# A change to a kernel

A Trainium2 kernel in raw Bass. Each change is traced through the code before it is run; then its result is given, and at the end why.

## The inputs

From the reference program:

~~~python
kernel_name = 'mk_gps_d1_gnn_r32_90b7ad'
~~~

The reference program's inputs, by name, type and shape:

~~~text
x: float32 [3125, 256]
src: int32 [50000]
dst: int32 [50000]
L0_gnn_W1: float32 [256, 512]
L0_gnn_b1: float32 [512]
L0_gnn_g1: float32 [512]
L0_gnn_bt1: float32 [512]
L0_gnn_W2: float32 [512, 256]
L0_gnn_b2: float32 [256]
L0_gnn_g2: float32 [256]
L0_gnn_bt2: float32 [256]
L0_gnn_eps_gin: float32 []
L0_mix_Wq: float32 [4, 256, 256]
L0_mix_Wk: float32 [4, 256, 256]
L0_mix_Wv: float32 [4, 256, 256]
L0_mix_Wo: float32 [4, 256, 256]
L0_mix_bo: float32 [4, 256]
L0_mix_ln1_g: float32 [4, 256]
L0_mix_ln1_b: float32 [4, 256]
L0_mix_W1: float32 [4, 256, 1024]
L0_mix_b1: float32 [4, 1024]
L0_mix_W2: float32 [4, 1024, 256]
L0_mix_b2: float32 [4, 256]
L0_mix_ln2_g: float32 [4, 256]
L0_mix_ln2_b: float32 [4, 256]
L0_ffn_router_w: float32 [8, 256]
L0_ffn_w1: float32 [8, 256, 256]
L0_ffn_b1: float32 [8, 256]
L0_ffn_w2: float32 [8, 256, 256]
L0_ffn_b2: float32 [8, 256]
~~~

## The kernel

This version passes the check below. Parts that the changes do not touch are left out, as marked.

~~~python
from contextlib import ExitStack
import concourse.bass as bass
from concourse import mybir
F32 = mybir.dt.float32
F16 = mybir.dt.float16
I32 = mybir.dt.int32
U32 = mybir.dt.uint32
ALU = mybir.AluOpType
ACT = mybir.ActivationFunctionType
AX = mybir.AxisListType.X
ds = bass.ds
N, D, L, E = 3125, 256, 4, 8
P = 128
TT = 125
TG = 5
GT = TT * TG
NG = N // GT
NT = N // TT
KC = D // P
FF = 4 * D
FC = FF // P
HEADS, DH = 8, 32
SCALE = DH ** -0.25
# ... lines 24 to 28 left out
RING = 12
NPAIR = RING // 2
assert L * NG * RING >= NEG_
GF = 2 * D
GC = GF // P
W_UP = 64.0
K_UP = 256.0
C_DOWN = 1.0 / (W_UP * K_UP)
PARTS = ((0, 375), (375, 250))
PAIRS = ((0, 250), (250, 250), (500, 125))
PASSES = ((0, 0), (0, 1), (1, 0))
# ... lines 40 to 46 stand in the diff
        def sb(name, shape, dt):
            return ctx.enter_context(nc.sbuf_tensor(name, shape, dt))
        def sem(name):
            return ctx.enter_context(nc.semaphore(name))
        X = sb("X", [TT, NT * D], F32)
        Z = sb("Z", [TT, (NT + 1) * D], F32)
# ... lines 53 to 56 left out
        wb32 = sb("WBs", [P, WB], F32)[:, :]
        hid32 = sb("HID", [P, FC * GT], F32)[:, :]
        WBs = wb32.bitcast(F16).rearrange("p (s n) -> p s n", s=2)
        HID = hid32.bitcast(F16).rearrange("p (s c n) -> p s c n", s=2, c=FC)
        H1 = sb("H1", [TT, TG, D], F32)
# ... lines 62 to 65 left out
        STB = sb("STB", [P, WBS], F32)
        BIAS = sb("BIAS", [2 * L, 2 * D], F16)
        SEL = sb("SEL", [2 * L, L, TT], F16)
        PRM = sb("PRM", [P, NPRM], F32)
        PR0 = sb("PR0", [P, 2 * KC], F32)
        IDF = sb("IDF", [P, P], F32)
# ... lines 72 to 77 left out
        KMX = sb("KMX", [P, KC, NG], F32)
        KM = sb("KM", [P, KC], F32)
        NKB = sb("NKB", [P, KC], F32)
        KSUM = sb("KSUM", [P, KC, NG], F32)
        RKS = sb("RKS", [P, 2, KC], F32)
# ... lines 83 to 89 stand in the diff
        KE = hid32[:, 0:KC * GT].rearrange("p (c n) -> p c n", c=KC)
        KT = hid32[:TT, KC * GT:KC * GT + 2 * TG * P].bitcast(F16).rearrange(
            "p (s m j c) -> p s m j c", s=2, m=KC, j=TG)
        XIN = QS
        DSTI, DSTF = KV[:TT, 0:ER].bitcast(I32), KV[:TT, ER:2 * ER]
        JUNK = KV[:TT, 2 * ER:2 * ER + NT * ER].rearrange("p (t n) -> p t n", t=NT)
        ONES = hid32[:, 2800:2800 + P]
        CNT = sb("CNT", [TT, NT + 1], F32)
# ... lines 98 to 113 left out
        IOTA = sb("IOTA", [P, TT], F16)
        IDXR = sb("IDXR", [P, RING, 4], I32)
        LOC = sb("LOC", [P, RING, 2], F32)
        OH = sb("OH", [P, RING, 2, TT], F16)
        GAT = KV[:, 0:RING * 2 * D].bitcast(F16).rearrange("p (r c n) -> p r c n", r=RING, c=2)
        GPR = sb("GPR", [P, 3 * GC + 3 * KC], F32)
        GW1 = wb32[:, 0:KC * GF]
        TH = KV[:, 0:GC * N].rearrange("p (c n) -> p c n", c=GC)
        ZT = hid32[:, 0:KC * GT].rearrange("p (c n) -> p c n", c=KC)
# ... lines 123 to 125 left out
        BVE = sb("BVE", [P, 4, GC], F32)
# ... lines 127 to 137 left out
        RM = Z[:, 2000:2000 + 6 * NT].rearrange("p (k t) -> p k t", k=6)
        R8 = sb("R8", [TT, E], F32)
        R8I = sb("R8I", [TT, E], I32)
        CB = Z[:, 9 * NT * E:10 * NT * E].rearrange("p (t e) -> p t e", e=E)
        CBG = wb32[:TT, 3560:3560 + TG * E]
        CT = wb32[:E, 2670:2670 + GT]
        XHL = QN[:, :, :].bitcast(F16)
# ... lines 145 to 150 stand in the diff
                self.MV = sb(f"MV{k}", [TT, TG, 2], F32)
                self.VE = sb(f"VE{k}", [TT, TG], F32)
                self.RS = sb(f"RS{k}", [TT, TG], F32)
                self.MR = sb(f"MR{k}", [TT, TG], F32)
# ... lines 155 to 160 left out
                self.lo = sem(f"ln{k}_lo")
        UX, U1, U2, U3 = Unit("x"), Unit("1"), Unit("2"), Unit("3")
        names = """list_step bn_step x_loaded x_used xn_hl_hi xn_hl_lo xn_stored z_init consts consts0 prm0_loaded prm_loaded wa_loaded wa_used wa_split wb_loaded wb_used wb_split k_mm k_evac k_max v_hi q_max qv_mm qv_evac q_exp q_sum q_rinv q_norm q_turned q_hi q_lo kmax_all k_bias ke ke_turned kt_hi kt_lo ctx_zero ctx_mm ctx_acc ctx_lo m_mm m_lo ao_mm ao_evac f1_mm g_hi g_lo f2_mm f2_evac eps_ready out_stored xhl_free held dst_loaded cnt cnt_mm g_list list_ready consts1 bias_step oh_loc oh_done agg_mm agg_add gw_loaded zs z_turned zt t_mm t_evac t_stat bn_mv bn_b xhl_loaded xhl_used th_relu th_hi th_lo y_mm y_evac y_stat r_relu r_turned x1 x_in_loaded x_in_used x_plus mw_loaded mw_used mw_split rw_lo x_tok log_mm log rt comb cbg cb_turned ct cb_mm cb_add e1_mm eg_hi eg_lo e2_mm e_out""".split()
        S = {n: sem(n) for n in names}
# ... lines 165 to 167 left out
        def hold(engine, semaphore, value):
            engine.wait_ge(semaphore, value)
            engine.sem_inc(S["held"], 1)
# ... lines 171 to 175 left out
        def _(sp):
# ... lines 177 to 179 left out
            sp.dma_start(BSF, a["bias"]).then_inc(S["prm0_loaded"], 16)
# ... lines 181 to 194 left out
            def edges_of(n):
                for r in range(RING):
                    start = sp.value_load(LROW[0:1, ds(n * RING + r, 1)], min_val=0, max_val=EDGES)
                    sp.wait_ge(S["agg_mm"], n * RING + r + 1)
                    sp.wait_ge(S["oh_loc"], n * RING + r + 1)
# ... lines 200 to 213 stand in the diff
                        .then_inc(S["wa_loaded"], 16)
                with sp.Fori(0, NG - 1) as g:
                    next_wa(l, g)
                    edges_of(l * NG + g + 1)
                next_wa(l, NG - 1)
            sp.wait_ge(S["f2_evac"], L * NG * TG + 1)
# ... lines 220 to 299 left out
                pool.tensor_scalar(STB[:, :], STB[:, :], W_UP, 0.0, ALU.mult, ALU.add).then_inc(S["wb_split"], 1)
# ... lines 301 to 385 left out
        def _(pe):
            pe.sem_inc(S["q_turned"], 1)
            pe.sem_inc(S["ke_turned"], 2)
            pe.sem_inc(S["ctx_mm"], 2)
# ... lines 390 to 393 left out
            pe.sem_inc(S["agg_mm"], RING)
            for U in (U1, U2, U3):
                pe.sem_inc(U.turned, 1)
            def turn(U, u, H, free, pairs=(0, 1, 2)):
                for i in pairs:
                    off, w = PAIRS[i]
                    pe.wait_ge(U.h, u * TG + (2 * i + 2 if i < 2 else TG))
                    if i in free:
                        pe.wait_ge(*free[i])
                    for t in range(w // TT):
                        for c in range(KC):
                            last = pe.transpose(PT[:, i % 2, c * 250 + t * TT:c * 250 + (t + 1) * TT],
                                                H[:, 2 * i + t, c * P:(c + 1) * P], IDF[:TT, :TT])
                    last.then_inc(U.turned, 1)
            def mm3(out, lhs, rhs, chunks, more=False):
                for k in range(chunks):
                    for s, (x, y) in enumerate(PASSES):
                        last = pe.matmul(out, lhs(x, k), rhs(y, k), start=(k == 0 and s == 0),
# ... lines 412 to 418 stand in the diff
            pe.wait_ge(S["g_list"], 6)
            pe.matmul(TM[:, 1, :], ONES, DIAG.rearrange("p w h n -> p (w h n)"), start=True, stop=True).then_inc(S["cnt_mm"], 1)
            pe.wait_ge(S["list_ready"], 3)
            def bias(out, l, w):
                return pe.matmul(out, SEL[:, ds(l, 1), :].rearrange("p a c -> p (a c)"), BIAS[:, w * D:(w + 1) * D],
                                 start=False, stop=True)
            def k_product(l, g, n):
                pe.wait_ge(U1.lo, 3 * n + 4)
                pe.wait_ge(S["k_evac"], 4 * n + 1)
                for m in range(KC):
                    for p, (off, w) in enumerate(PARTS):
# ... lines 430 to 443 stand in the diff
                    for t in range(w // TT):
                        for c in range(KC):
                            last = pe.transpose(PT[:, i % 2, c * 250 + t * TT:c * 250 + (t + 1) * TT],
                                                QN[:, 2 * i + t, c * P:(c + 1) * P], IDF[:TT, :TT])
                    last.then_inc(S["q_turned"], 1)
            def attention_out(l, g, n, first, second):
                for j in range(TG):
                    if j == 0:
                        pe.wait_ge(*first)
                        pe.wait_ge(S["q_lo"], 3 * n + 4)
# ... lines 454 to 459 left out
                    bias(TM[:TT, j % 2, :D], l, 0).then_inc(S["ao_mm"], 1)
            def aggregate(n, u, free):
                pe.wait_ge(S["oh_done"], n * RING + 2 * u + 2)
                pe.wait_ge(*free)
                for h in range(2):
                    r = 2 * u + h
                    pe.wait_ge(gathered[u], 64 * n + 64)
                    for c in range(2):
                        for s in range(2):
                            last = pe.matmul(TM[:TT, u % 2, h * D:(h + 1) * D], OH[:, r, c, :], GAT[:, r, c, s * D:(s + 1) * D],
# ... lines 470 to 483 left out
            def ff2(l, n, j, free=None):
# ... lines 485 to 488 left out
                elif j > 1:
                    pe.wait_ge(S["f2_evac"], n * TG + j)
                mm3(TM[:TT, j % 2, :D], lambda x, k: HID[:, x, k, j * TT:(j + 1) * TT],
                    lambda y, k: WBs[:, y, W20 + k * D:W20 + (k + 1) * D], FC, more=True)
                bias(TM[:TT, j % 2, :D], l, 1).then_inc(S["f2_mm"], 1)
            def step(l, g, n, free, before, after):
# ... lines 495 to 506 left out
                if after:
                    turn(U2, n + 1, H2, {0: (U1.lo, 3 * (n + NG) + 1), 2: (U2.lo, 3 * (n + 1) + 2)}, (0, 1))
                ff2(l, n, 3)
                if after:
                    turn(U2, n + 1, H2, {0: (U1.lo, 3 * (n + NG) + 1), 2: (U2.lo, 3 * (n + 1) + 2)}, (2,))
                ff2(l, n, 4)
            with pe.Fori(0, L) as l:
                pe.wait_ge(S["wa_split"], 3 * (l * NG + NG))
# ... lines 515 to 545 stand in the diff
                        last = pe.matmul(FFP[:, 0, m * D:(m + 1) * D], CTX[:, x, m, :],
                                         WAs[:, y, WO0 + m * D:WO0 + (m + 1) * D], start=(s == 0), stop=(s == 2))
                last.then_inc(S["m_mm"], 1)
                pe.wait_ge(S["m_lo"], 6 * l + 6)
                pe.wait_ge(S["wb_split"], 3 * (l * NG + NG))
                n0 = l * NG
                attention_out(l, 0, n0, (S["ctx_acc"], (n0 + NG) * KC + 1), (S["ctx_acc"], (n0 + NG) * KC + 2))
                turn(U2, n0, H2, {0: (U1.lo, 3 * (n0 + NG) + 1), 2: (U2.lo, 3 * n0 + 2)})
                step(l, 0, n0, (S["ao_evac"], (n0 + 1) * TG + 1), False, True)
                with pe.Fori(1, NG - 1) as g:
                    n = l * NG + g
# ... lines 557 to 563 stand in the diff
                    pe.wait_ge(S["zs"], g + 1)
                    pe.wait_ge(S["zt"], 3 * g + 1 + (1 if i == 2 else 0))
                    for t in range(w // TT):
                        for c in range(KC):
                            last = pe.transpose(PT[:, i % 2, c * 250 + t * TT:c * 250 + (t + 1) * TT],
                                                H1[:, 2 * i + t, c * P:(c + 1) * P], IDF[:TT, :TT])
                    last.then_inc(S["z_turned"], 1)
                pe.wait_ge(S["zt"], 3 * g + 4)
                for m in range(GC):
                    for p, (off, w) in enumerate(PARTS):
                        pe.wait_ge(S["t_evac"], 8 * g + 2 * m + p + 1)
                        for k in range(KC):
                            last = pe.matmul(FFP[:, 2 * (m % 2) + p, :w], GW1[:, k * GF + m * P:k * GF + (m + 1) * P],
                                             ZT[:, k, off:off + w], start=(k == 0), stop=(k == KC - 1))
                        last.then_inc(S["t_mm"], 1)
            pe.wait_ge(S["wa_split"], 3 * (L + 1) * NG)
            with pe.Fori(0, NG) as g:
                pe.wait_ge(S["th_lo"], g * GC + GC)
                pe.wait_ge(S["xhl_loaded"], 16 * g + 16)
                for m in range(KC):
                    for p, (off, w) in enumerate(PARTS):
# ... lines 585 to 590 left out
                        tiles = range(off // TT, (off + w) // TT)
                        for j in tiles:
                            for s in range(2):
                                last = pe.matmul(FFP[:, 2 * m + p, j * TT - off:(j + 1) * TT - off],
# ... lines 595 to 597 left out
            with pe.Fori(0, NG) as g:
                pe.wait_ge(S["r_relu"], KC * (g + 1))
                for j in range(TG):
                    if j != 1:
                        pe.wait_ge(S["x1"], g * TG + (j if j else 1))
                    for c in range(KC):
                        last = pe.transpose(TM[:TT, j % 2, c * P:(c + 1) * P], ZT[:, c, j * TT:(j + 1) * TT], IDF[:, :])
# ... lines 605 to 628 left out
            with pe.Fori(0, NG) as g:
                with pe.Fori(0, E // 2) as h:
                    for q in range(2):
                        e, x = h * 2 + q, g * E + h * 2 + q
                        for m in range(KC):
                            pe.wait_ge(S["eg_lo"], 4 * x + 2 * m + 2)
                            for p, (off, w) in enumerate(PARTS):
                                mm3(FFP[:, 2 * m + p, :w],
                                    lambda s, k: MW[:, s, ds(e * (4 * D) + (k * D + m * P), P)],
                                    lambda s, k: ft(s, k, g * GT + off, w), KC).then_inc(S["e1_mm"], 1)
# ... lines 639 to 647 left out
        def _(act):
            act.sem_inc(S["k_evac"], 1)
            def split_hi(stage, loaded, W, w, split, i, g):
                act.wait_ge(loaded, 16 * i + 16)
                act.activation(W[:, 0, ds(g * w, w)], stage[:, :], ACT.Copy, scale=W_UP).then_inc(split, 1)
            def split_hi_a(i, g):
                split_hi(STA, S["wa_loaded"], WAs, WAS, S["wa_split"], i, g)
            def ln_hi(U, u, g, scale, bias):
                for i, (off, w) in enumerate(PAIRS):
                    act.wait_ge(U.turned, 3 * u + i + 2)
                    for c in range(KC):
                        ps = PT[:, i % 2, c * 250:c * 250 + w]
                        act.activation(ft(0, c, g * GT + off, w), ps, ACT.Identity,
                                       bias=bias[:, c:c + 1], scale=scale[:, c:c + 1]).then_inc(U.hi, 1)
                        act.activation(ps, ps, ACT.Identity,
                                       bias=bias[:, c:c + 1], scale=scale[:, c:c + 1]).then_inc(U.hi, 1)
# ... lines 664 to 670 stand in the diff
                        act.wait_ge(S["xhl_free"], g + 1)
# ... lines 672 to 681 stand in the diff
                                   ACT.Copy, scale=W_UP).then_inc(S["q_hi"], 1)
            def phase_a(l, g, n, with_q):
                for m in range(KC):
                    for p, (off, w) in enumerate(PARTS):
                        act.wait_ge(S["k_mm"], 4 * n + 2 * m + p + 1)
# ... lines 687 to 704 stand in the diff
                        ps = FFP[:, 2 * (m % 2) + p, :w]
                        act.wait_ge(S["f1_mm"], 16 * n + 2 * m + p + 1)
                        act.activation(HID[:, 0, m, off:off + w], ps, ACT.Gelu, bias=PRM[:, 8 + m:9 + m],
                                       scale=1 / W_UP).then_inc(S["g_hi"], 1)
                        act.activation(ps, ps, ACT.Gelu, bias=PRM[:, 8 + m:9 + m],
                                       scale=1 / W_UP).then_inc(S["g_hi"], 1)
# ... lines 711 to 735 stand in the diff
                ln_hi(U2, n0 + 1, 1, PRM[:, 4:6], PRM[:, 6:8])
                split_hi_a(n0 + NG, 0)
                with act.Fori(1, NG - 1) as g:
                    n = l * NG + g
                    gelu(n)
                    ln_hi(U1, n + NG - 1, g - 1, PRM[:, 0:2], PRM[:, 2:4])
                    ln_hi(U2, n + 1, g + 1, PRM[:, 4:6], PRM[:, 6:8])
                    split_hi_a(n + NG, g)
# ... lines 744 to 750 stand in the diff
            act.sem_inc(S["ct"], 1)
            act.wait_ge(S["gw_loaded"], 80)
            with act.Fori(0, NG) as g:
                for i, (off, w) in enumerate(PAIRS):
                    act.wait_ge(S["z_turned"], 3 * g + i + 2)
                    act.activation(ZT[:, :, off:off + w],
                                   PT[:, i % 2, 0:500].rearrange("p (c w) -> p c w", c=KC)[:, :, :w],
                                   ACT.Copy).then_inc(S["zt"], 1)
                for m in range(GC):
                    for p, (off, w) in enumerate(PARTS):
                        act.wait_ge(S["t_mm"], 8 * g + 2 * m + p + 1)
                        act.activation(TH[:, m, ds(g * GT + off, w)], FFP[:, 2 * (m % 2) + p, :w], ACT.Identity,
                                       bias=GPR[:, m:m + 1]).then_inc(S["t_evac"], 1)
            act.wait_ge(S["bn_b"], 1)
            with act.Fori(0, NG) as g:
                for m in range(GC):
                    act.activation(TH[:, m, ds(g * GT, GT)], TH[:, m, ds(g * GT, GT)], ACT.Relu,
                                   bias=BVE[:, 3, m:m + 1], scale=BVE[:, 2, m:m + 1]).then_inc(S["th_relu"], 1)
                hold(act, S["y_mm"], 4 * g + 1)
                for m in range(GC):
                    hold(act, S["th_relu"], g * GC + m + 1)
                    act.activation(HID[:, 0, m, :], TH[:, m, ds(g * GT, GT)], ACT.Copy).then_inc(S["th_hi"], 1)
                for m in range(KC):
                    for p, (off, w) in enumerate(PARTS):
                        act.wait_ge(S["y_mm"], 4 * g + 2 * m + p + 2)
                        act.activation(Y[:, m, ds(g * GT + off, w)], FFP[:, 2 * m + p, :w], ACT.Identity,
                                       bias=GPR[:, 3 * GC + m:3 * GC + m + 1], scale=1 / W_UP).then_inc(S["y_evac"], 1)
            act.wait_ge(S["bn_b"], 2)
            with act.Fori(0, NG) as g:
                act.wait_ge(S["r_turned"], g * TG + 1)
                for c in range(KC):
                    act.activation(ZT[:, c, :], Y[:, c, ds(g * GT, GT)], ACT.Relu, bias=BVE[:, 3, c:c + 1],
                                   scale=BVE[:, 2, c:c + 1]).then_inc(S["r_relu"], 1)
# ... lines 784 to 796 left out
            with act.Fori(0, NG) as g:
                with act.Fori(0, E // 2) as h:
                    for q in range(2):
                        e, x = h * 2 + q, g * E + h * 2 + q
                        for m in range(KC):
                            for p, (off, w) in enumerate(PARTS):
                                ps = FFP[:, 2 * m + p, :w]
                                hold(act, S["e1_mm"], 4 * x + 2 * m + p + 1)
                                act.activation(HID[:, 0, 2 * q + m, off:off + w], ps, ACT.Gelu,
                                               bias=EB1[:, ds(e * KC + m, 1)], scale=1 / W_UP).then_inc(S["eg_hi"], 1)
                                act.activation(ps, ps, ACT.Gelu, bias=EB1[:, ds(e * KC + m, 1)],
                                               scale=1 / W_UP).then_inc(S["eg_hi"], 1)
        @block.vector
        def _(v):
# ... lines 811 to 813 left out
            v.sem_inc(U1.lo, 1)
            v.sem_inc(U2.lo, 1)
            v.sem_inc(U3.lo, 1)
            v.sem_inc(S["oh_loc"], RING)
            v.sem_inc(S["agg_add"], 1)
# ... lines 819 to 827 left out
            def norm(U, u, src, dst):
                v.wait_ge(U.scales, 3 * u + 3)
                for j in range(TG):
                    v.tensor_scalar(dst(j), src(j), U.RS[:, j:j + 1], U.MR[:, j:j + 1], ALU.mult,
                                    ALU.subtract).then_inc(U.h, 1)
            def ln_lo(U, u, g):
                for i, (off, w) in enumerate(PAIRS):
                    v.wait_ge(U.hi, 12 * u + 4 * (i + 1))
# ... lines 836 to 842 stand in the diff
                norm(UX, g, lambda j: XIN[:, j, :], tile)
                v.wait_ge(UX.h, (g + 1) * TG)
                v.sem_inc(S["x_used"], 1)
                for j in range(TG):
                    v.wait_ge(S["xn_hl_hi"], g * TG + j + 1)
                    last = v.tensor_tensor(XHL[:, j, D:2 * D], tile(j), XHL[:, j, 0:D], ALU.subtract)
                last.then_inc(S["xn_hl_lo"], 1)
# ... lines 850 to 856 stand in the diff
            for t in range(1, NT):
                v.tensor_scalar(JUNK[:, t, :], DSTF, float(t * TT), 0.0, ALU.is_lt, ALU.add,
                                accum_out=CNT[:, t:t + 1]).then_inc(S["cnt"], 1)
            v.wait_ge(S["cnt_mm"], 1)
            v.tensor_copy(SEG[:, :], TM[:, 0, 0:NT + 1]).then_inc(S["list_step"], 1)
            v.wait_ge(S["list_step"], 2)
            v.tensor_tensor(GRF[:, 0, 0:NT], SEG[:, 1:NT + 1], SEG[:, 0:NT], ALU.subtract).then_inc(S["list_step"], 1)
            v.wait_ge(S["list_step"], 3)
            v.tensor_scalar(GRI[:, :], GRF[:, 0, 0:NT], 1 / EG, 255 / 512, ALU.mult, ALU.add).then_inc(S["list_step"], 1)
            v.wait_ge(S["list_step"], 4)
            v.tensor_copy(GRF[:, 1, 0:NT], GRI[:, :]).then_inc(S["list_step"], 1)
# ... lines 868 to 876 left out
            v.tensor_tensor(GRF[:, 0, 0:NT], GRF[:, 3, 1:NT + 1], GRF[:, 3, 0:NT], ALU.subtract).then_inc(S["list_step"], 1)
            v.wait_ge(S["consts"], 10)
            v.tensor_scalar(KIDX[:, 1, :], KIDX[:, 0, :], float(EG), None, ALU.mult).then_inc(S["list_step"], 1)
# ... lines 880 to 906 left out
            v.tensor_scalar(BSR, BSR, EVEN[:, 1:2], None, ALU.mult).then_inc(S["bias_step"], 1)
            v.wait_ge(S["bias_step"], 6)
            v.scalar_tensor_tensor(BIAS[:, :], BSH, EVEN[:, 0:1], BSR, ALU.mult, ALU.add).then_inc(S["g_list"], 1)
            v.wait_ge(S["cnt_mm"], 2)
            v.tensor_copy(LROW[0:1, :], TM[0:1, 1, :]).then_inc(S["list_ready"], 1)
            v.tensor_scalar(TBF[:, :], TM[:, 1, 256:512], float(TT), None, ALU.mult).then_inc(S["list_ready"], 1)
# ... lines 913 to 915 left out
            def one_hot(n, u):
                hold(v, idx_loaded[u], 32 * n + 32)
                for r in (2 * u, 2 * u + 1):
                    v.tensor_scalar(LOC[:, r, :], IDXR[:, r, :].rearrange("p (c w) -> p w c", w=2)[:, 1, :],
                                    TBF[:, ds(n * RING + r, 1)], None, ALU.subtract).then_inc(S["oh_loc"], 1)
                v.wait_ge(S["agg_mm"], n * RING + 2 * u + 2)
                for r in (2 * u, 2 * u + 1):
                    v.wait_ge(S["oh_loc"], (n + 1) * RING + r + 1)
                    for c in range(2):
                        last = v.tensor_scalar(OH[:, r, c, :], IOTA[:, :], LOC[:, r, c:c + 1], None, ALU.is_equal)
                    last.then_inc(S["oh_done"], 1)
            def sums(n, u):
                for h in range(2):
                    r = 2 * u + h
                    tile = v.value_load(LROW[0:1, ds(256 + (n * RING + r), 1)], min_val=0, max_val=NT)
                    z = Z[:, ds(tile * D, D)]
# ... lines 932 to 939 stand in the diff
                                           FT[:, 0, :, ds(g * GT + off, w)], ALU.mult, ALU.subtract)\
# ... lines 941 to 947 stand in the diff
                v.wait_ge(S["q_norm"], n * TG + 1)
                for j in range(TG + 1):
                    if j < TG:
                        q = TM[:TT, j % 2, 0:D].rearrange("p (h c) -> p h c", h=HEADS)
                        v.wait_ge(S["v_hi"], n * TG + j + 1)
                        v.tensor_reduce(QMX[:, j, :], q, AX, ALU.max).then_inc(S["q_max"], 1)
                        v.tensor_tensor(V[:, 1, ds(g * (TG * D) + j * D, D)], TM[:TT, j % 2, D:2 * D],
                                        V[:, 0, ds(g * (TG * D) + j * D, D)], ALU.subtract)
                        v.wait_ge(S["q_max"], n * TG + j + 1)
# ... lines 957 to 962 stand in the diff
                                        AX, ALU.add).then_inc(S["q_sum"], 1)
                        v.wait_ge(S["q_sum"], n * TG + j)
                        v.reciprocal(RINV[:, j - 1, :], QSUM[:, j - 1, :]).then_inc(S["q_rinv"], 1)
            A_S, F_S = 1 / (W_UP * W_UP), 1 / W_UP
            def residual(n, g, done, scale, evac, j):
                x = X[:, ds(g * (TG * D) + j * D, D)]
                v.wait_ge(done, n * TG + j + 1)
                v.scalar_tensor_tensor(x, TM[:TT, j % 2, :D], scale, x, ALU.mult, ALU.add).then_inc(evac, 1)
# ... lines 971 to 980 left out
            def ln_lo_pair(U, u, g, i):
                off, w = PAIRS[i]
                v.wait_ge(U.hi, 12 * u + 4 * (i + 1))
                v.tensor_tensor(FT[:, 1, :, ds(g * GT + off, w)],
                                PT[:, i % 2, 0:500].rearrange("p (c w) -> p c w", c=KC)[:, :, :w],
                                FT[:, 0, :, ds(g * GT + off, w)], ALU.subtract).then_inc(U.lo, 1)
# ... lines 987 to 991 left out
            def step(g, n, before, after):
# ... lines 993 to 995 left out
                st1 = lambda j: tile_stats(U1, n + NG, g, S["f2_evac"], n, j)
# ... lines 997 to 1041 left out
                out(4)
                st1(3)
                st1(4)
                moments(U1, n + NG)
# ... lines 1046 to 1051 stand in the diff
                v.wait_ge(S["k_max"], n0 + NG)
                v.tensor_reduce(KM[:, :], KMX[:, :, :], AX, ALU.max).then_inc(S["kmax_all"], 1)
                v.memset(CTXA[:, :, :], 0.0).then_inc(S["ctx_zero"], 1)
# ... lines 1055 to 1073 stand in the diff
                v.wait_ge(S["ctx_lo"], 3 * l + 1)
# ... lines 1075 to 1093 stand in the diff
                    tile_stats(U2, n0, 0, S["ao_evac"], n0, j)
                moments(U2, n0)
                normalise(U2, n0, 0, H2)
                ln_lo(U2, n0, 0)
                for u in range(NPAIR):
                    one_hot(n0, u)
                step(0, n0, False, True)
                with v.Fori(1, NG - 1) as g:
                    step(g, l * NG + g, True, True)
# ... lines 1103 to 1109 stand in the diff
                v.tensor_copy(H1[:, :, :], Z[:, ds(g * (TG * D), TG * D)].rearrange("p (j d) -> p j d", j=TG)).then_inc(S["zs"], 1)
                for m in range(GC):
                    for p, (off, w) in enumerate(PARTS):
                        hold(v, S["t_evac"], 8 * g + 2 * m + p + 5)
                        v.bn_stats(BST[:, m, ds(g * 12 + p * 6, 6)], TH[:, m, ds(g * GT + off, w)]).then_inc(S["t_stat"], 1)
# ... lines 1115 to 1119 left out
            with v.Fori(0, NG) as g:
# ... lines 1121 to 1124 left out
                for m in range(KC):
                    for p, (off, w) in enumerate(PARTS):
                        hold(v, S["y_evac"], 4 * g + 2 * m + p + 5)
                        v.bn_stats(BST[:, m, ds(g * 12 + p * 6, 6)], Y[:, m, ds(g * GT + off, w)]).then_inc(S["y_stat"], 1)
# ... lines 1129 to 1210 left out
            with v.Fori(0, NG) as g:
                with v.Fori(0, E // 2) as h:
# ... lines 1213 to 1219 left out
                    for q in range(2):
                        e, x = h * 2 + q, g * E + h * 2 + q
                        for j in range(TG):
# ... lines 1223 to 1225 left out
                            v.scalar_tensor_tensor(xt_, TM[:TT, j % 2, :D],
                                                   CB[:, :, :].rearrange("p t e -> p (t e)")[:, ds(g * (TG * E) + e + j * E, 1)],
                                                   xt_, ALU.mult, ALU.add).then_inc(S["e_out"], 1)
_SHAPES = {}
def kernel(**inputs):
# ... lines 1231 to 1238 left out
    def pad(w, n):
        return np.concatenate([w, np.zeros((*w.shape[:-1], n - w.shape[-1]), w.dtype)], -1)
    wa = pad(np.concatenate([cols(np.concatenate([i["L0_mix_Wq"], i["L0_mix_Wv"]], -1)), cols(i["L0_mix_Wk"]),
                             cols(i["L0_mix_Wo"])], -1), WA)
    wa = np.concatenate([wa, pad(cols(i["L0_gnn_W2"]), WA)[None]], 0)
    wb = pad(np.concatenate([cols(i["L0_mix_W1"]), cols(i["L0_mix_W2"])], -1), WB)
    def vec(b):
# ... lines 1246 to 1252 stand in the diff
        "prm": prm,
        "bias": np.repeat(np.concatenate([i["L0_mix_bo"], i["L0_mix_b2"]], -1), 2, axis=0),
        "eps": i["L0_gnn_eps_gin"].reshape(1, 1),
        "wa": wa.reshape(L + 1, P, NG, WAS),
        "wb": wb.reshape(L, P, NG, WBS),
# ... lines 1258 to 1276 left out
~~~

## The check

Each version is built for the chip and then run in the instruction-level simulator with its race detector on. The run must end, and the outputs must be finite and agree with the reference within bounds. A version can fail by a data race, a semaphore race, a deadlock, NaN or inf, wrong values, a read of memory that it has not written, or a refusal by the build. The simulator fills memory that was never written with NaN and refuses most reads of bytes that still belong to an earlier tile.

## Change 1, to the kernel above

~~~diff
--- before.py
+++ after.py
@@ -40,7 +40,7 @@
 QV0, K0, WO0, WA = 0, KC * 2 * D, KC * 3 * D, 2050
 W10, W20, WB = 0, KC * FF, 4100
 WAS, WBS = WA // NG, WB // NG
-NPRM = 16
+NPRM = 20
 def build(nc, a, stop=""):
     ctx = ExitStack()
     with ctx:
@@ -83,7 +83,6 @@
         CTXA = hid32[:, 3500:3500 + KC * P].rearrange("p (c n) -> p c n", c=KC)
         CTXM = hid32[:, 3200:3200 + KC * P].rearrange("p (c n) -> p c n", c=KC)
         CTX = hid32[:, 4000:4000 + KC * P].bitcast(F16).rearrange("p (s c n) -> p s c n", s=2, c=KC)
-        MF = hid32[:, 2600:2600 + KC * D].rearrange("p (c n) -> p c n", c=KC)
         M = sb("M", [P, 2, KC, D], F16)
         KR = KV[:, 0:KC * N].rearrange("p (c n) -> p c n", c=KC)
         V = KV[:TT, KC * N:KC * N + NT * D].bitcast(F16).rearrange("p (s n) -> p s n", s=2)
@@ -145,6 +144,8 @@
         FFP = ctx.enter_context(nc.psum_tensor("FFP", [P, 4, 512], F32))
         PT = ctx.enter_context(nc.psum_tensor("PT", [P, 2, 512], F32))
         TM = ctx.enter_context(nc.psum_tensor("TM", [P, 2, 512], F32))
+        KTP = [b.rearrange("p b c -> p (b c)")[:TT, :TG * P].rearrange("p (j c) -> p j c", j=TG)
+               for b in (PT[:, :, :], FFP[:, 0:2, :])]
         class Unit:
             def __init__(self, k):
                 self.ST = sb(f"ST{k}", [TT, TG, 6], F32)
@@ -200,14 +201,14 @@
                     sp.dma_start(IDXR[:, r, :], a["edges"][ds(start, EG), :].rearrange("(p c) w -> p (c w)", c=2))\
                         .then_inc(idx_loaded[r // 2], 16)
             with sp.Fori(0, L) as l:
-                sp.wait_ge(U1.lo, 15 * l + 16)
+                sp.wait_ge(U1.lo, 15 * l + 13)
                 sp.dma_start(PRM[:, :], a["prm"][ds(l, 1)].rearrange("a p c -> p (a c)"))\
                     .then_inc(S["prm_loaded"], 16)
-                edges_of(l * NG)
                 with sp.Fori(0, NG) as g:
                     sp.wait_ge(S["wb_used"], l * NG + g + 1)
                     sp.dma_start(STB[:, :], a["wb"][ds(l, 1), :, ds(g, 1), :].rearrange("b p a c -> p (b a c)"))\
                         .then_inc(S["wb_loaded"], 16)
+                edges_of(l * NG)
                 def next_wa(l, g):
                     sp.wait_ge(S["wa_used"], l * NG + g + NG + 1)
                     sp.dma_start(STA[:, :], a["wa"][ds(l + 1, 1), :, ds(g, 1), :].rearrange("b p a c -> p (b a c)"))\
@@ -412,7 +413,7 @@
                                          stop=(not more and k == chunks - 1 and s == len(PASSES) - 1))
                 return last
             pe.wait_ge(S["consts"], 10)
-            with pe.Fori(0, NG) as g:
+            with pe.Fori(0, NG - 1) as g:
                 turn(U1, g, H1, {0: (U1.lo, g * 3 + 1), 2: (U1.lo, g * 3 + 2)})
             pe.wait_ge(S["cnt"], NT - 1)
             pe.matmul(TM[:, 0, 0:NT + 1], ONES[:TT], CNT[:, :], start=True, stop=True).then_inc(S["cnt_mm"], 1)
@@ -430,14 +431,15 @@
                         mm3(FFP[:, 2 * m + p, :w],
                             lambda x, k: WAs[:, x, K0 + k * D + m * P:K0 + k * D + (m + 1) * P],
                             lambda y, k: ft(y, k, g * GT + off, w), KC).then_inc(S["k_mm"], 1)
-            def qv_product(l, g, n):
-                for j in range(TG):
+            def qv_product(l, g, n, tiles=range(TG)):
+                for j in tiles:
                     if j != 1:
                         pe.wait_ge(S["qv_evac"], n * TG + 1 + (j - 1 if j else 0))
                     mm3(TM[:TT, j % 2, :], lambda x, k: ft(x, k, g * GT + j * TT, TT),
                         lambda y, k: WAs[:, y, QV0 + k * 2 * D:QV0 + (k + 1) * 2 * D], KC).then_inc(S["qv_mm"], 1)
-            def turn_q(n):
-                for i, (off, w) in enumerate(PAIRS):
+            def turn_q(n, pairs=(0, 1, 2)):
+                for i in pairs:
+                    off, w = PAIRS[i]
                     pe.wait_ge(S["q_norm"], n * TG + (2 * i + 2 if i < 2 else TG) + 1)
                     if i != 1:
                         pe.wait_ge(S["q_lo"], n * 3 + 1 + (1 if i else 0))
@@ -515,31 +517,44 @@
                 pe.wait_ge(S["f2_evac"], l * NG * TG + 1)
                 k_product(l, 0, l * NG)
                 qv_product(l, 0, l * NG)
+                u4 = l * NG + NG - 1
+                turn(U1, u4, H1, {0: (U2.lo, 3 * l * NG + 1), 2: (U1.lo, 3 * u4 + 2)})
+                pe.wait_ge(U1.lo, 3 * u4 + 4)
                 with pe.Fori(1, NG) as g:
                     n = l * NG + g
                     k_product(l, g, n)
-                    turn_q(n - 1)
-                    qv_product(l, g, n)
+                    turn_q(n - 1, (0, 1))
+                    qv_product(l, g, n, (0,))
+                    turn_q(n - 1, (2,))
+                    qv_product(l, g, n, range(1, TG))
                 turn_q(l * NG + NG - 1)
-                with pe.Fori(0, NG) as g:
+                def turn_k(g, m):
                     b = (l * NG + g) * KC
-                    for m in range(KC):
-                        pe.wait_ge(S["ke"], b + m + 1)
-                        pe.wait_ge(S["kt_lo"], b + m + 1)
-                        bank = (PT, FFP)[m]
-                        for j in range(TG):
-                            last = pe.transpose(bank[:TT, j // 4, (j % 4) * P:(j % 4 + 1) * P],
-                                                KE[:, m, j * TT:(j + 1) * TT], IDF[:, :])
-                        last.then_inc(S["ke_turned"], 1)
-                    for m in range(KC):
-                        pe.wait_ge(S["kt_lo"], b + m + 3)
-                        pe.wait_ge(S["ctx_acc"], b + m + 1)
-                        for j in range(TG):
-                            for s, (x, y) in enumerate(PASSES):
-                                last = pe.matmul(TM[:, m, :P], V[:, x, ds(g * (TG * D) + (j * D + m * P), P)],
-                                                 KT[:, y, m, j, :], start=(j == 0 and s == 0),
-                                                 stop=(j == TG - 1 and s == 2))
-                        last.then_inc(S["ctx_mm"], 1)
+                    pe.wait_ge(S["ke"], b + m + 1)
+                    pe.wait_ge(S["kt_lo"], b + m + 1)
+                    for j in range(TG):
+                        last = pe.transpose(KTP[m][:, j, :], KE[:, m, j * TT:(j + 1) * TT], IDF[:, :])
+                    last.then_inc(S["ke_turned"], 1)
+                def context(g, m):
+                    b = (l * NG + g) * KC
+                    pe.wait_ge(S["kt_lo"], b + m + 3)
+                    pe.wait_ge(S["ctx_acc"], b + m + 1)
+                    for j in range(TG):
+                        for s, (x, y) in enumerate(PASSES):
+                            last = pe.matmul(TM[:, m, :P], V[:, x, ds(g * (TG * D) + (j * D + m * P), P)],
+                                             KT[:, y, m, j, :], start=(j == 0 and s == 0),
+                                             stop=(j == TG - 1 and s == 2))
+                    last.then_inc(S["ctx_mm"], 1)
+                pe.wait_ge(S["q_lo"], 3 * (l * NG + NG) + 1)
+                turn_k(0, 0)
+                turn_k(0, 1)
+                context(0, 0)
+                with pe.Fori(1, NG) as g:
+                    turn_k(g, 0)
+                    context(g - 1, 1)
+                    turn_k(g, 1)
+                    context(g, 0)
+                context(NG - 1, 1)
                 pe.wait_ge(S["ctx_lo"], 3 * l + 3)
                 for m in range(KC):
                     for s, (x, y) in enumerate(PASSES):
@@ -557,7 +572,6 @@
                     step(l, g, n, (S["f2_evac"], n * TG + 1), True, True)
                 n4 = n0 + NG - 1
                 step(l, NG - 1, n4, (S["f2_evac"], n4 * TG + 1), True, False)
-                turn(U1, n4 + NG, H1, {0: (U1.lo, 3 * (n4 + NG) + 1), 2: (U1.lo, 3 * (n4 + NG) + 2)})
             pe.wait_ge(S["gw_loaded"], 80)
             with pe.Fori(0, NG) as g:
                 for i, (off, w) in enumerate(PAIRS):
@@ -664,7 +678,7 @@
             act.wait_ge(S["prm0_loaded"], 48)
             act.activation(EPSB[:, 1:2], EPSB[:, 0:1], ACT.Identity, bias=1.0, scale=1.0).then_inc(S["eps_ready"], 1)
             act.wait_ge(S["eps_ready"], 1)
-            with act.Fori(0, NG) as g:
+            def rows_of_xn(g):
                 for j in range(TG):
                     act.wait_ge(UX.h, g * TG + j + 1)
                     if j == 0:
@@ -672,10 +686,15 @@
                     act.activation(XHL[:, j, 0:D], xt(g * TG + j), ACT.Copy).then_inc(S["xn_hl_hi"], 1)
                     act.activation(Z[:, ds(g * (TG * D) + j * D, D)], xt(g * TG + j), ACT.Copy,
                                    scale=EPSB[:, 1:2]).then_inc(S["z_init"], 1)
+            with act.Fori(0, NG - 1) as g:
+                rows_of_xn(g)
+                split_hi_a(g, g)
                 ln_hi(U1, g, g, PR0[:, 0:KC], PR0[:, KC:2 * KC])
-                split_hi_a(g, g)
-            def q_hi(g, n):
-                for i, (off, w) in enumerate(PAIRS):
+            rows_of_xn(NG - 1)
+            split_hi_a(NG - 1, NG - 1)
+            def q_hi(g, n, pairs=(0, 1, 2)):
+                for i in pairs:
+                    off, w = PAIRS[i]
                     act.wait_ge(S["q_turned"], 3 * n + i + 2)
                     act.activation(FT[:, 0, :, ds(g * GT + off, w)],
                                    PT[:, i % 2, 0:500].rearrange("p (c w) -> p c w", c=KC)[:, :, :w],
@@ -687,18 +706,20 @@
                         act.activation(KR[:, m, ds(g * GT + off, w)], FFP[:, 2 * m + p, :w], ACT.Copy)\
                             .then_inc(S["k_evac"], 1)
                 if with_q:
-                    q_hi(g - 1, n - 1)
-                hold(act, S["f2_evac"], l * NG * TG + 1)
-                split_hi(STB, S["wb_loaded"], WBs, WBS, S["wb_split"], n, g)
+                    q_hi(g - 1, n - 1, (0, 1))
                 for j in range(TG + 1):
                     if j < TG:
                         act.wait_ge(S["qv_mm"], n * TG + j + 1)
                         act.activation(V[:, 0, ds(g * (TG * D) + j * D, D)], TM[:TT, j % 2, D:2 * D], ACT.Copy)\
                             .then_inc(S["v_hi"], 1)
+                    if j == 0 and with_q:
+                        q_hi(g - 1, n - 1, (2,))
                     if j >= 1:
                         act.wait_ge(S["qv_evac"], n * TG + j + 1)
                         act.activation(QS[:, j - 1, :], QS[:, j - 1, :], ACT.Exp, scale=SCALE / W_UP)\
                             .then_inc(S["q_exp"], 1)
+                hold(act, S["f2_evac"], l * NG * TG + 1)
+                split_hi(STB, S["wb_loaded"], WBs, WBS, S["wb_split"], n, g)
             def gelu(n):
                 for m in range(FC):
                     for p, (off, w) in enumerate(PARTS):
@@ -711,25 +732,30 @@
             with act.Fori(0, L) as l:
                 n0 = l * NG
                 phase_a(l, 0, n0, False)
+                act.wait_ge(S["prm_loaded"], 16 * l + 16)
+                ln_hi(U1, n0 + NG - 1, NG - 1, PRM[:, 16:18], PRM[:, 18:20])
                 with act.Fori(1, NG) as g:
                     phase_a(l, g, l * NG + g, True)
                 q_hi(NG - 1, n0 + NG - 1)
                 act.wait_ge(S["k_bias"], l + 1)
-                with act.Fori(0, NG) as g:
+                def k_exp(g, m):
+                    act.wait_ge(S["ke_turned"], (l * NG + g) * KC + m + 1)
+                    act.activation(KE[:, m, :], KR[:, m, ds(g * GT, GT)], ACT.Exp, bias=NKB[:, m:m + 1],
+                                   scale=SCALE / W_UP, accum_out=KSUM[:, m, ds(g, 1)]).then_inc(S["ke"], 1)
+                def kt_hi(g, m):
                     b = (l * NG + g) * KC
-                    for m in range(KC):
-                        act.wait_ge(S["ke_turned"], b + m + 1)
-                        act.activation(KE[:, m, :], KR[:, m, ds(g * GT, GT)], ACT.Exp, bias=NKB[:, m:m + 1],
-                                       scale=SCALE / W_UP, accum_out=KSUM[:, m, ds(g, 1)]).then_inc(S["ke"], 1)
-                    for m in range(KC):
-                        bank = (PT, FFP)[m]
-                        act.wait_ge(S["ke_turned"], b + m + 3)
-                        act.wait_ge(S["ctx_mm"], b + m + 1)
-                        act.activation(KT[:, 0, m, 0:4, :], bank[:TT, 0, :].rearrange("p (j c) -> p j c", j=4), ACT.Copy,
-                                       scale=K_UP).then_inc(S["kt_hi"], 1)
-                        act.activation(KT[:, 0, m, 4, :], bank[:TT, 1, :P], ACT.Copy,
-                                       scale=K_UP).then_inc(S["kt_hi"], 1)
-                act.wait_ge(S["prm_loaded"], 16 * l + 16)
+                    act.wait_ge(S["ke_turned"], b + m + 3)
+                    act.wait_ge(S["ctx_mm"], b + m + 1)
+                    act.activation(KT[:, 0, m, :, :], KTP[m], ACT.Copy, scale=K_UP).then_inc(S["kt_hi"], 1)
+                k_exp(0, 0)
+                with act.Fori(0, NG - 1) as g:
+                    k_exp(g, 1)
+                    kt_hi(g, 0)
+                    k_exp(g + 1, 0)
+                    kt_hi(g, 1)
+                k_exp(NG - 1, 1)
+                kt_hi(NG - 1, 0)
+                kt_hi(NG - 1, 1)
                 hold(act, S["m_mm"], l + 1)
                 ln_hi(U2, n0, 0, PRM[:, 4:6], PRM[:, 6:8])
                 gelu(n0)
@@ -744,7 +770,6 @@
                 gelu(n0 + NG - 1)
                 ln_hi(U1, n0 + 2 * NG - 2, NG - 2, PRM[:, 0:2], PRM[:, 2:4])
                 split_hi_a(n0 + 2 * NG - 1, NG - 1)
-                ln_hi(U1, n0 + 2 * NG - 1, NG - 1, PRM[:, 0:2], PRM[:, 2:4])
             act.sem_inc(S["zt"], 1)
             act.sem_inc(S["t_evac"], 4)
             act.sem_inc(S["y_evac"], 4)
@@ -836,7 +861,7 @@
                     v.tensor_tensor(FT[:, 1, :, ds(g * GT + off, w)],
                                     PT[:, i % 2, 0:500].rearrange("p (c w) -> p c w", c=KC)[:, :, :w],
                                     FT[:, 0, :, ds(g * GT + off, w)], ALU.subtract).then_inc(U.lo, 1)
-            with v.Fori(0, NG) as g:
+            def first_norms(g):
                 tile = lambda j: X[:, ds(g * (TG * D) + j * D, D)]
                 hold(v, S["x_loaded"], 16 * g + 16)
                 stats(UX, g, lambda j: XIN[:, j, :])
@@ -850,7 +875,10 @@
                 stats(U1, g, tile)
                 v.wait_ge(U1.turned, 3 * g + 1)
                 norm(U1, g, tile, lambda j: H1[:, j, :])
+            with v.Fori(0, NG - 1) as g:
+                first_norms(g)
                 ln_lo(U1, g, g)
+            first_norms(NG - 1)
             v.wait_ge(S["dst_loaded"], 16)
             v.tensor_copy(DSTF, DSTI).then_inc(S["list_step"], 1)
             v.wait_ge(S["list_step"], 1)
@@ -932,8 +960,9 @@
                     v.wait_ge(S["agg_mm"], (n + 1) * RING + 2 * u + 2)
                     v.wait_ge(S["agg_add"], n * RING + r + 1)
                     v.tensor_tensor(z, TM[:TT, u % 2, h * D:(h + 1) * D], z, ALU.add).then_inc(S["agg_add"], 1)
-            def q_lo(g, n):
-                for i, (off, w) in enumerate(PAIRS):
+            def q_lo(g, n, pairs=(0, 1, 2)):
+                for i in pairs:
+                    off, w = PAIRS[i]
                     v.wait_ge(S["q_hi"], 3 * n + i + 1)
                     v.scalar_tensor_tensor(FT[:, 1, :, ds(g * GT + off, w)],
                                            PT[:, i % 2, 0:500].rearrange("p (c w) -> p c w", c=KC)[:, :, :w], W_UP,
@@ -941,7 +970,7 @@
                         .then_inc(S["q_lo"], 1)
             def phase_a(g, n, with_q):
                 if with_q:
-                    q_lo(g - 1, n - 1)
+                    q_lo(g - 1, n - 1, (0, 1))
                 v.wait_ge(S["k_evac"], 4 * n + 5)
                 v.tensor_reduce(KMX[:, :, ds(g, 1)].rearrange("p c a -> p (c a)"), KR[:, :, ds(g * GT, GT)], AX, ALU.max)\
                     .then_inc(S["k_max"], 1)
@@ -957,6 +986,8 @@
                         v.tensor_tensor(QS[:, j, :].rearrange("p (h c) -> p h c", h=HEADS), q,
                                         QMX[:, j, :].unsqueeze(2).to_broadcast([TT, HEADS, DH]), ALU.subtract)\
                             .then_inc(S["qv_evac"], 1)
+                    if j == 0 and with_q:
+                        q_lo(g - 1, n - 1, (2,))
                     if j >= 1:
                         v.wait_ge(S["q_exp"], n * TG + j)
                         v.tensor_reduce(QSUM[:, j - 1, :], QS[:, j - 1, :].rearrange("p (h c) -> p h c", h=HEADS),
@@ -1046,6 +1077,7 @@
             with v.Fori(0, L) as l:
                 n0 = l * NG
                 phase_a(0, n0, False)
+                ln_lo(U1, n0 + NG - 1, NG - 1)
                 with v.Fori(1, NG) as g:
                     phase_a(g, l * NG + g, True)
                 q_lo(NG - 1, n0 + NG - 1)
@@ -1055,19 +1087,29 @@
                 v.wait_ge(S["kmax_all"], l + 1)
                 v.tensor_scalar(NKB[:, :], KM[:, :], -SCALE / W_UP, None, ALU.mult).then_inc(S["k_bias"], 1)
                 hold(v, S["ctx_zero"], l + 1)
-                with v.Fori(0, NG) as g:
+                def kt_lo(g, m):
+                    v.wait_ge(S["kt_hi"], (l * NG + g) * KC + m + 1)
+                    v.scalar_tensor_tensor(KT[:, 1, m, :, :], KTP[m], K_UP, KT[:, 0, m, :, :], ALU.mult, ALU.subtract)\
+                        .then_inc(S["kt_lo"], 1)
+                def ctx_add(g, m):
                     b = (l * NG + g) * KC
-                    for m in range(KC):
-                        bank = (PT, FFP)[m]
-                        v.wait_ge(S["kt_hi"], 2 * b + 2 * m + 2)
-                        v.scalar_tensor_tensor(KT[:, 1, m, 0:4, :], bank[:TT, 0, :].rearrange("p (j c) -> p j c", j=4),
-                                               K_UP, KT[:, 0, m, 0:4, :], ALU.mult, ALU.subtract)
-                        v.scalar_tensor_tensor(KT[:, 1, m, 4, :], bank[:TT, 1, :P], K_UP,
-                                               KT[:, 0, m, 4, :], ALU.mult, ALU.subtract).then_inc(S["kt_lo"], 1)
-                    for m in range(KC):
-                        v.wait_ge(S["ctx_mm"], b + m + 3)
-                        v.wait_ge(S["ctx_acc"], b + m + 1)
-                        v.tensor_tensor(CTXA[:, m, :], TM[:, m, :P], CTXA[:, m, :], ALU.add).then_inc(S["ctx_acc"], 1)
+                    v.wait_ge(S["ctx_mm"], b + m + 3)
+                    v.wait_ge(S["ctx_acc"], b + m + 1)
+                    v.tensor_tensor(CTXA[:, m, :], TM[:, m, :P], CTXA[:, m, :], ALU.add).then_inc(S["ctx_acc"], 1)
+                kt_lo(0, 0)
+                kt_lo(0, 1)
+                ctx_add(0, 0)
+                with v.Fori(1, NG) as g:
+                    kt_lo(g, 0)
+                    ctx_add(g - 1, 1)
+                    kt_lo(g, 1)
+                    ctx_add(g, 0)
+                ctx_add(NG - 1, 1)
+                v.wait_ge(S["ke"], (n0 + NG) * KC)
+                v.tensor_reduce(RKS[:, 0, :], KSUM[:, :, :], AX, ALU.add).then_inc(S["m_lo"], 1)
+                v.wait_ge(S["m_lo"], 6 * l + 1)
+                v.reciprocal(RKS[:, 1, :], RKS[:, 0, :]).then_inc(S["m_lo"], 1)
+                v.wait_ge(S["m_lo"], 6 * l + 2)
                 v.wait_ge(S["ctx_acc"], (n0 + NG) * KC + 2)
                 v.scalar_tensor_tensor(CTXM[:, :, :], CTXA[:, :, :], C_DOWN, MASK[:, :].unsqueeze(1).to_broadcast([P, KC, P]),
                                        ALU.mult, ALU.mult).then_inc(S["ctx_lo"], 1)
@@ -1075,19 +1117,14 @@
                 v.tensor_copy(CTX[:, 0, :, :], CTXM[:, :, :]).then_inc(S["ctx_lo"], 1)
                 v.wait_ge(S["ctx_lo"], 3 * l + 2)
                 v.tensor_tensor(CTX[:, 1, :, :], CTXM[:, :, :], CTX[:, 0, :, :], ALU.subtract).then_inc(S["ctx_lo"], 1)
-                v.wait_ge(S["ke"], (n0 + NG) * KC)
-                v.tensor_reduce(RKS[:, 0, :], KSUM[:, :, :], AX, ALU.add).then_inc(S["m_lo"], 1)
-                v.wait_ge(S["m_lo"], 6 * l + 1)
-                v.reciprocal(RKS[:, 1, :], RKS[:, 0, :]).then_inc(S["m_lo"], 1)
-                v.wait_ge(S["m_lo"], 6 * l + 2)
                 v.wait_ge(S["m_mm"], l + 1)
                 for m in range(KC):
-                    v.tensor_scalar(MF[:, m, :], FFP[:, 0, m * D:(m + 1) * D], RKS[:, 1, m:m + 1], None, ALU.mult)\
+                    v.tensor_scalar(M[:, 0, m, :], FFP[:, 0, m * D:(m + 1) * D], RKS[:, 1, m:m + 1], None, ALU.mult)\
                         .then_inc(S["m_lo"], 1)
-                v.wait_ge(S["m_lo"], 6 * l + 4)
-                v.tensor_copy(M[:, 0, :, :], MF[:, :, :]).then_inc(S["m_lo"], 1)
-                v.wait_ge(S["m_lo"], 6 * l + 5)
-                v.tensor_tensor(M[:, 1, :, :], MF[:, :, :], M[:, 0, :, :], ALU.subtract).then_inc(S["m_lo"], 1)
+                for m in range(KC):
+                    v.wait_ge(S["m_lo"], 6 * l + 3 + m)
+                    v.scalar_tensor_tensor(M[:, 1, m, :], FFP[:, 0, m * D:(m + 1) * D], RKS[:, 1, m:m + 1],
+                                           M[:, 0, m, :], ALU.mult, ALU.subtract).then_inc(S["m_lo"], 1)
                 for j in range(TG):
                     residual(n0, 0, S["ao_mm"], A_S, S["ao_evac"], j)
                 for j in range(TG):
@@ -1103,7 +1140,6 @@
                 n4 = n0 + NG - 1
                 step(NG - 1, n4, True, False)
                 normalise(U1, n4 + NG, NG - 1, H1)
-                ln_lo(U1, n4 + NG, NG - 1)
             v.wait_ge(S["agg_add"], L * NG * RING + 1)
             with v.Fori(0, NG) as g:
                 v.wait_ge(S["z_turned"], 3 * g + 1)
@@ -1246,7 +1282,7 @@
         return np.swapaxes(b.reshape(*b.shape[:-1], -1, P), -1, -2)
     g1, b1 = vec(i["L0_mix_ln1_g"]), vec(i["L0_mix_ln1_b"])
     nxt = lambda t: np.concatenate([t[1:], np.zeros_like(t[:1])], 0)
-    prm = np.concatenate([nxt(g1), nxt(b1), vec(i["L0_mix_ln2_g"]), vec(i["L0_mix_ln2_b"]), vec(i["L0_mix_b1"])], -1)
+    prm = np.concatenate([nxt(g1), nxt(b1), vec(i["L0_mix_ln2_g"]), vec(i["L0_mix_ln2_b"]), vec(i["L0_mix_b1"]), g1, b1], -1)
     data = {
         "x": i["x"],
         "prm0": np.concatenate([g1[0], b1[0]], -1),
~~~

### Trace

1. Hunks in order:
- NPRM 16→20. MF view removed. KTP added: flat [125, 5, 128] views of PT banks 0-1 and FFP banks 0-1.
- SP: PRM wait 15l+16→15l+13; `edges_of(l*NG)` moves behind the wb loads.
- PE: start-up turns four U1 units, not five. Unit `u4` is turned after `qv_product(l, 0, ...)`. `turn_q` is split around tile 0 of the qv product. K turning and context are pipelined. The turn at the layer end is gone.
- ACT: `split_hi_a` comes before `ln_hi`; last start-up `ln_hi` removed; u4 uses PRM 16:20; pair 2 of q_hi and the wb split move; k_exp and kt_hi interleave; kt_hi increments once per m.
- DVE: matching moves; RKS computed earlier; M made straight from FFP. Host: prm gains g1, b1.

2. PRM columns. g1 and b1 give KC=2 columns each: 2+2+2+2+8+2+2 = 20. Columns 16:18 are g1 and 18:20 are b1 of layer l. Unit u4 = 5l+4 is the last group's input norm of layer l, so the unshifted parameters are right. For l=0 they equal PR0. PRM growth is 16 bytes per partition, negligible.

3. Does the PRM DMA overwrite parameters in use? U1.lo starts at 1 and gains 3 per unit. The last user of the old 0:4 columns is unit 5l+3, whose end is 3(5l+3)+4 = 15l+13, the new value. Its ACT reads precede its DVE subtractions, and gelu and U2 reads are earlier in ACT's strict FIFO. For l=0: 13 = four units. ACT waits `prm_loaded, 16 * l + 16` before the first read, now before u4's ln_hi. Safe.

4. SP order. Could wb loads wait on edges? `wb_used` comes from splitting in phase A, which needs none of this layer's edges. GAT lies over KR in KV, so gathers belong after phase A. The edge waits (`agg_mm` l·60+r+1) are for the previous group. The wait guarding the LROW read at l=0 is in left-out lines; the old U1.lo 16 did not cover LROW either, since DVE writes LROW after all the norms.

5. Turn of u4, free list `{0: (U2.lo, 3*l*NG+1), 2: (U1.lo, 3*u4+2)}`. PT's last use is U1 unit u4−1, whose pair 2 in bank 0 ends at U1.lo 3·u4+1, which is not in the list. Does anything order it? The turn waits `U.h, u*TG+2`. DVE produces those h increments in `first_norms(NG-1)` after `ln_lo(U1, 3)` for l=0, and in `normalise(U1, n4 + NG...)` after the last step for l≥1. DVE is a strict FIFO and the h-carrying instruction starts behind those subtractions. The step's inner ln_lo_pair lines are partly left out, but the unit's lo is needed before the later layer anyway. Bank 1 is older still. The same h wait covers it.

6. H1 must hold u4 until it is turned. Its next writer is `normalise` of unit u4+1 in the step for g=1, after U1.turned 3(u4+1)+1, with turned starting at 1. The list section runs meanwhile at l=0; printed names there (TM, GRF, LROW) are not H1. Some views are left out.

7. Deadlock at a layer start? PE: k(0), qv(0), turn u4, wait U1.lo 3u4+4. ACT: phase_a(0), wb split, PRM wait, ln_hi. DVE: phase_a(0), ln_lo. SP: PRM, then wb. None needs a later item of another. After the wait PT is free, so `turn_q(n-1, (0, 1))` may write bank 1 without a q_lo wait. Next, k_product at l=0, g=1 needs U1.lo 7, already reached.

8. Phase A at n=1. PE: k(1), turn pairs 0,1 of n=0, qv tile 0, turn pair 2 (q_norm 6, q_lo 2), qv 1-4. ACT: k_evac, q_hi 0,1, v_hi 0, q_hi 2, v_hi 1. DVE: q_lo 0,1, KMX, tile 0, q_lo 2, tile 1. PE's pair 2 needs q_lo of pair 0, which is DVE's first item. DVE q_lo 2 needs q_hi=3, and ACT gives it with only qv_mm 6 and q_turned 4 behind it. Tile 1 of qv has no wait, yet tile 0 waited qv_evac n·5+1, which covers the previous group. FT group g−1 is written after its products. No cycle appears.

9. wb split after the exps: could Pool hold q_norm of this n behind wb_split? Then ACT's loop must finish without q_norm of n. It needs qv_evac, and DVE needs q_norm n·5+1, the previous group's. So the loop ends either way.

10. KTP geometry. Tiles j=0..3 fill 512 floats, a full bank; j=4 starts at 512 in the next bank. No transpose crosses a bank; the ACT and DVE reads of 640 floats span two, and the DVE op has only one PSUM tensor input. Legal.

11. K pipeline counts, ke_turned, ctx_mm starting at 2, b=2g. k_exp(g,m) needs 2g+m+1, reached by turn_k(g−1,m): the KE half is free. kt_hi(g,m) needs ke_turned 2g+m+3, this turn, and ctx_mm 2g+m+1, context(g−1,m): KT free. turn_k needs kt_lo 2g+m+1; the passing count implies a start of 2, so kt_lo(g−1,m) has finished with the bank. kt_hi is now one per m: `(l*NG+g)*KC+m+1` matches.

12. Orders by hand. g=0: PE T00 T01 C00; ACT E00 E01 H00 E10 H01; DVE L00 L01 A00. E10 needs T00. PE's C00 needs L00, from H00. g=1: PE T10 C01 T11 C10; ACT E11 H10 E20 H11; DVE L10 A01 L11 A10. H10 needs C00, done before T10. H11 needs C01, before T11. E11 needs T01. C10 needs ctx_acc 3, A00. Last: ACT E41 H40 H41, PE T40 C31 T41 C40 C41, DVE L40 A31 L41 A40 A41. All counters rise in the (g,m) order. No cycle.

13. Entry and exit. PE waits q_lo 3(l·5+5)+1, so PT is read out; FFP banks were evacuated by ACT before E01. At exit, m_mm writes FFP bank 0 after C41 waited for kt_lo(4,1), the last reader. The context's TM writes follow DVE's last qv reads through ke, k_bias and DVE FIFO.

14. M: m_lo gives 1,2 for RKS, 3,4 for M high, 5,6 for M low; waits 6l+3+m match each high half, and PE waits 6l+6. The reduce waits all ke. Reads of FFP end before PE reuses it. M's old readers precede m_mm on PE. Same numbers as through MF.

15. Tail: the last layer's unit is normalised but never turned. PE's z turns wait zs, behind DVE's last PT reads; z_turned stands behind the ff2 matmuls, keeping ZT off HID while it is read. GNN waits shown do not use U1.lo.

16. The removal of the layer-end turn leaves U2's first wait, U1.lo 3(n0+5)+1 = 3u4+4, met by the moved unit. No printed fault remains. The riskiest access is PE's write of PT bank 0 for u4, closed by `pe.wait_ge(U.h, ...)` over DVE's FIFO. The residual risk is a left-out alias or Pool wait. The forecast is that it will pass.

Verdict before the run: it passes the check (chance of passing: 80 in 100).

### Result

The version failed with a data race.

~~~text
RaceCondition: Single-core race (core 0)
WRITE(H1) without proper synchronization with prior op WRITE(H1) which is DVE instruction #3149, but this WRITE is only synchronized with DVE instructions through #3148.
Prior Instruction I-8875 : DVE TensorScalarPtr wait:S[ln1_scales]>=R[DVE_tmp_8872] out=[dt.float32@H1_set:[[1280, 125], [1, 256]]] in=[dt.float32@X_set+5120:[[6400, 125], [1, 256]], dt.float32@RS1_set:[[5, 125], [1, 1]], dt.float32@MR1_set:[[5, 125], [1, 1]]] op0=AluOpType.mult reverse0=False op1=AluOpType.subtract reverse1=False apply_transpose=False is_tensor_scalar_addr=False is_scalar_tensor_tensor=False is_tensor_tensor_scan=False negate_second_output=False  update:S[ln1_h]++1
Current Instruction I-8893 : DVE TensorCopy out=[dt.float32@H1_set:[[1280, 125], [1, 1280]]] in=[dt.float32@Z_set:R[DVE_tmp_8898][[6656, 125], [1, 1280]]]  update:S[zs]++1
~~~

## Trying a fix

The message names two DVE writes of `H1`. The prior one, #3149, is tile 0 of `normalise(U1, n4 + NG, NG - 1, H1)` in the last layer: its input starts at 5120 = 4 * 1280. The current one is the `v.tensor_copy(H1[:, :, :], Z[...])` that raises `zs`, synchronized with DVE only through #3148. Before the change, PE's turn waited `U1.h`, ACT's `ln_hi` waited `turned`, and `ln_lo(U1, n4 + NG, NG - 1)` waited `U1.hi`, so DVE learned of its own norms. Removing that `ln_lo` with the layer-end turn cut the chain; the next layer's moved turn restores it for all layers but the last. DVE must wait for its five norms before the copies. `U1.h` counts 5 per unit over 25 units: 125. One wait after the layer loop keeps the deferred turn.

~~~diff
--- before.py
+++ after.py
@@ -1142,4 +1142,5 @@
                 normalise(U1, n4 + NG, NG - 1, H1)
             v.wait_ge(S["agg_add"], L * NG * RING + 1)
+            v.wait_ge(U1.h, (L + 1) * NG * TG)
             with v.Fori(0, NG) as g:
                 v.wait_ge(S["z_turned"], 3 * g + 1)
~~~

The last unit is 24, and its fifth norm brings `U1.h` to 125, exactly `(L + 1) * NG * TG`, so the wait ends and covers all five writes of `H1`. Those norms need `U1.turned` only up to units 0 to 23, which are turned, so no deadlock follows here. No memory is added. The remaining risk is a left-out tail wait that still expects unit 24's `turned` or `lo` counts, or another access that the removed chain ordered. Chance of passing: 84 in 100.

The patched version passed the check.

The run confirms that waiting for 125 on `U1.h` removes the race and that no later wait hangs; the patched version was not run on a chip. The patch cures the fault: DVE now waits for its own five norms before `v.tensor_copy(H1[:, :, :], ...)`. It gives up only their overlap with that copy; the deferred turn stays. The forecast's "need `U1.turned` only up to units 0 to 23" rests on the left-out body of `normalise`.

## Why change 1 failed

The deciding rule comes from the race message: for this checker, two DVE writes of the same bytes need a wait, direct or through other engines, or an explicit drain between them, and queue order does not count. Before the change the round trip through PE and ACT supplied it.

The waits left before the tail copy do not. `agg_add` counts the aggregation adds, and `z_turned` at 3g+1 = 1 is raised by no turn of this unit.

On a chip the harm is unclear (not run). The Trainium skill's VectorE page says that DRAIN does not make a same-engine read-after-write safe; the pair here is a write after a write.

The trace in hindsight. Step 15 went wrong. It says "the last layer's unit is normalised but never turned" and then checks only PT, ZT over HID, and whether the printed GNN waits use `U1.lo`. It never asks what writes H1 next, although `v.tensor_copy(H1[:, :, :], ...)` is printed shortly after the removed `ln_lo`. Step 6 asked that question for H1 but followed only the route into the step for g=1, where it relies on `U1.turned`. Listing what the removed `ln_lo` had waited for, and comparing it with `agg_add` and `z_turned`, would have shown no wait over the last five `U1.h` increments.

Step 16 repeated the gap: it considered what the removed turn meant for U2 in the next layer, and not for the exit from the loop. Its "No printed fault remains" is false, since both writes and the waits before the copy are tied to printed lines.

Step 5 is loosely argued. It takes "starts behind those subtractions" as the closing fact, which is issue order. What PE waits for is the later DVE increment, made on completion. The patched version leaves that part unchanged and passes, so no fault was shown there.

To carry over. When a change removes a round trip through other engines, list the waits it carried and find the next access to each buffer that they covered, on every path, the exit from a loop included. On one DVE queue, two writes of the same bytes still need a wait or an explicit drain between them for this checker.
